# A change to a kernel

A Trainium2 kernel in raw Bass. Each change is traced through the code before it is run; then its result is given, and at the end why.

## The inputs

From the reference program:

~~~python
kernel_name = 'mk_recurrent_d2_jaxref_r8_d0f701'
~~~

The reference program's inputs, by name, type and shape:

~~~text
L0_attn_q: float32 [2, 1024, 256]
L0_attn_Wq: float32 [256, 2048]
L0_attn_bq: float32 [2048]
L0_attn_Wk: float32 [256, 128]
L0_attn_bk: float32 [128]
L0_attn_Wv: float32 [256, 128]
L0_attn_bv: float32 [128]
L0_attn_Wo: float32 [2048, 256]
L0_attn_bo: float32 [256]
L0_ffn_router_weight: float32 [64, 256]
L0_ffn_e_bias: float32 [64]
L0_ffn_w_gate: float32 [64, 256, 88]
L0_ffn_w_up: float32 [64, 256, 88]
L0_ffn_w_down: float32 [64, 88, 256]
L0_ffn_sh_gate: float32 [256, 88]
L0_ffn_sh_up: float32 [256, 88]
L0_ffn_sh_down: float32 [88, 256]
L1_attn_weight_qkv: float32 [384, 256]
L1_attn_weight_proj: float32 [256, 256]
L1_ffn_w_fc: float32 [1024, 256]
L1_ffn_w_proj: float32 [256, 1024]
~~~

## The kernel

This version passes the check below. Parts that the changes do not touch are left out, as marked.

~~~python
from contextlib import ExitStack
import concourse.bass as bass
from concourse import mybir
F32 = mybir.dt.float32
F16 = mybir.dt.float16
I32 = mybir.dt.int32
I16 = mybir.dt.int16
ACT = mybir.ActivationFunctionType
ALU = mybir.AluOpType
AX = mybir.AxisListType
P = 128
BATCH, SEQ, D = 2, 1024, 256
NTOK = BATCH * SEQ
NT = NTOK // P
KH = D // P
HQ, DH = 16, 128
NE, FF, TOPK, GROUPS, TOPG = 64, 88, 8, 8, 4
PER_G = NE // GROUPS
# ... lines 19 to 21 left out
REP1 = NH1 // NKV1
GS1 = (REP1 + 2) * HD1
QKV1 = NKV1 * GS1
FF1 = 4 * D
# ... lines 26 to 29 left out
NG = NE // GE
# ... lines 31 to 33 left out
A_BITS, A_BASE = 0x0FF0, 0x0F00
XR = 8
WG = 2
# ... lines 37 to 64 stand in the diff
KV1 = NKV1 * HD1
LAST = NP - 1
AHEAD = 3
WSCALE = 256.0
QKV_PARTS = ((slice(0, REP1 * HD1), WSCALE * 0.5 / HD1 ** 0.5), (slice(REP1 * HD1, GS1), WSCALE))
def build(nc, q, router, Wkv, Wo, shared, sd, wgu_d, wdn_d, wqkv, wpo, wpo4, wfc, wpj, out):
    x_v = q.rearrange("p (t d) -> p t d", d=D)
    out_v = out.rearrange("b (t p) d -> p (b t) d", p=P)
    tok_d = nc.dram_tensor("tok_d", (NTOK + P, D + NE), F32, kind="Internal").ap()
# ... lines 74 to 76 left out
    with ExitStack() as ctx:
# ... lines 78 to 82 left out
        def bk_(i):
            return two[i // 2][:, (i % 2) * 512:(i % 2) * 512 + 512]
        x = sb("x", [P, NT, D])
        xr = sb("xr", [P, NT, D + NE])
        xn, s_sig = xr[:, :, 0:D], xr[:, :, D:D + NE]
# ... lines 88 to 90 left out
        wfcT = sb("wfcT", [P, KH, FF1], F16)
        wpjT = sb("wpjT", [P, FF1 // P, D], F16)
        wqT_hi = sb("wqT_hi", [P, KH, QKV1], F16)
        wqT_lo = sb("wqT_lo", [P, KH, QKV1], F16)
        wpoT = sb("wpoT", [P, KH, D])
        wpoS = [sb(f"wpoS{i}", [P, D]) for i in range(2)]
        WoS = sb("WoS", [P, D])
        router_s = sb("router_s", [P, KH * NE + NE])
        rwT = router_s[:, 0:KH * NE].rearrange("p (k e) -> p k e", k=KH)
        eb_b = router_s[:, KH * NE:KH * NE + NE]
        shared_s = sb("shared_s", [P, 2 * KH * FF + D])
        sgu = shared_s[:, 0:2 * KH * FF].rearrange("p (m k f) -> p m k f", m=2, k=KH)
        bo_b = shared_s[:, 2 * KH * FF:2 * KH * FF + D]
# ... lines 104 to 115 left out
        gwv = sb("gwv", [P, 2])
        thr = sb("thr", [P, 2])
        nthr = sb("nthr", [P, 2])
# ... lines 119 to 125 left out
        idxE = sb("idxE", [P, NE], I32)
        nmax = sb("nmax", [P, NT])
        rsum = sb("rsum", [P, NT])
        rinv = sb("rinv", [P, NT])
# ... lines 130 to 138 stand in the diff
        F = sb("F", [P, 14848])
        zero = F[:, 0:ZW0]
        def f_te(at):
            return F[:, at:at + 1024].rearrange("p (t e) -> p t e", t=NT)
# ... lines 143 to 158 left out
        Wk_s, Wv_s = [Wkv_s[:, 256 * i:256 * i + 256].rearrange("p (k n) -> p k n", k=KH) for i in range(2)]
# ... lines 160 to 163 left out
        sdn = F[0:FF, 14402:14658]
# ... lines 165 to 169 left out
        wfc_s, wpj_s = F[:, 0:2048], F[:, 2048:4096]
        wqkv_s = F[:, 4096:4864].rearrange("p (k n) -> p k n", k=KH)
        wpo4_s = F[:, 10752:11776]
        tern_tmp = F[:, 8704:10752]
        acc1 = F[:, 10752:14848].rearrange("p (t d) -> p t d", t=NT)
        oT = [F[:, 8128 + UW * i:8128 + UW * i + UW] for i in range(2)]
        at = [0]
        def l1(n):
            at[0] += n
            assert at[0] <= 10752, at
            return F[:, at[0] - n:at[0]]
        xh = [l1(GT * D).rearrange("p (q d) -> p q d", q=GT) for _ in range(2)]
        xT_hi, xT_lo = [l1(GT * D // 2).bitcast(F16).rearrange("p (k n) -> p k n", k=KH) for _ in range(2)]
# ... lines 183 to 185 left out
        pr = l1(D).rearrange("p (g r d) -> p g r d", r=REP1, d=HD1)
# ... lines 187 to 194 left out
        wgu = [w[:, 0:704].rearrange("p (e k n) -> p e k n", e=WG, k=KH) for w in ring]
        wdn = [w[0:FF, 704:1216].rearrange("p (e n) -> p e n", e=WG) for w in ring]
        xg = [W[:, 3648 + 320 * r:3968 + 320 * r] for r in range(7)] + [F[:, 7808:8128]]
        xgT = [W[:, 5888 + 256 * r:6144 + 256 * r].rearrange("p (k n) -> p k n", k=KH) for r in range(2)]
        hT = [W[0:FF, 6400 + 128 * r:6528 + 128 * r] for r in range(2)]
        eth = [W[:, 6656 + 128 * r:6656 + 128 * r + FF] for r in range(2)]
# ... lines 201 to 222 left out
        ld_w1 = sem("ld_w1")
        ld_wo = sem("ld_wo")
        ld_w2 = sem("ld_w2")
        ld_sh = sem("ld_sh")
        ld_e = [sem(f"ld_e{r}") for r in range(WR)]
        consts, ident_ready, zero_ready = sem("consts"), sem("ident_ready"), sem("zero_ready")
        pool_seq = sem("pool_seq")
        wos_done = sem("wos_done")
# ... lines 231 to 238 left out
        kv_ps, kv_ready, vt_ps, v_hi_ready, v_ready, gsum_ready, gw_ps, gw_ready, tern_ready, wq_hi_ready, wq_lo_ready = [sem(n) for n in (
# ... lines 240 to 243 left out
        sgu_ps, stanh_ready, shT_ready, sdn_ps, sy_ready, acc_init = [sem(n) for n in (
# ... lines 245 to 266 left out
        def heads(a):
            return a.unsqueeze(2).to_broadcast([P, NKV1, REP1, HD1])
# ... lines 269 to 276 left out
        def q_cols(w, cols):
            return w[:, :, :].rearrange("p k (g c) -> p (k g) c", c=GS1)[:, :, cols]
        def root_cols(p):
            return slice(0 if p + 2 < NP else 2 * GT, 3 * GT if p >= 0 else 2 * GT)
        block = ctx.enter_context(nc.Block())
        @block.sync
        def _(sp):
            for c in range(4):
                sp.dma_start(x[:, 4 * c:4 * c + 4, :], x_v[:, 4 * c:4 * c + 4, :]).then_inc(ld_x[c], 16)
                if c == 0:
                    sp.dma_start(router_s[:, :], router).then_inc(ld_w0, 16)
            sp.dma_start(Wkv_s, Wkv).then_inc(ld_kv, 16)
            sp.dma_start(A[:, 4096:8192], Wo).then_inc(ld_wo, 16)
            def clear(i):
                sp.dma_start(acc_d[i].rearrange("(p t) d -> p (t d)", p=P).rearrange("p (r z) -> p r z", z=ZW0),
                             zero.unsqueeze(1).to_broadcast([P, (NTOK + P) * D // P // ZW0, ZW0])).then_inc(acc_init, 16)
            def load_experts(g):
                r = g % WR
                sp.dma_start(ring[r][:, 0:704], wgu_d[g]).then_inc(ld_e[r], 16)
                sp.dma_start(ring[r][0:FF, 704:1216], wdn_d[g]).then_inc(ld_e[r], 16)
            sp.wait_ge(zero_ready, 1)
            clear(0)
            for h in range(2):
                sp.wait_ge(xn_ready, HT * h + HT)
                sp.wait_ge(sig_ready, h + 1)
                sp.dma_start(tok_v[:, HT * h:HT * h + HT, :], xr[:, HT * h:HT * h + HT, :]).then_inc(xn_stored, 16)
                if h == 0:
                    sp.dma_start(tok_d[NTOK:NTOK + P, :], xr[:, 0, :]).then_inc(xn_stored, 16)
                    sp.dma_start(shared_s[:, :], shared).then_inc(ld_sh, 16)
                    sp.dma_start(sdn, sd).then_inc(ld_sh, 16)
# ... lines 307 to 309 left out
            for g in range(2, WR):
                load_experts(g)
# ... lines 312 to 328 stand in the diff
            sp.wait_ge(y_ps, NE)
            sp.wait_ge(y_added[0], 16 * (NE // 2))
            load_acc(0, 0)
            load_acc(0, 1)
            sp.wait_ge(y_added[1], 16 * (NE // 2))
# ... lines 334 to 338 left out
            for p in range(NP):
                if p < LAST:
                    sp.wait_ge(out_ready, p + 1)
                for q_ in range(GT):
                    t = p + NP * q_
                    if p == LAST:
                        sp.wait_ge(out_last, q_ + 1)
                    sp.dma_start(out_v[:, t, :], x[:, t, :]).then_inc(out_stored, 16)
            sp.wait_ge(out_stored, 16 * NT)
        @block.gpsimd
        def _(pool):
            step = [0]
            def then(ins):
                step[0] += 1
                ins.then_inc(pool_seq, 1)
                pool.wait_ge(pool_seq, step[0])
# ... lines 355 to 366 left out
            then(pool.affine_select(out=before16[:, :], in_=before16[:, :], compare_op=ALU.is_gt, fill=-1.0,
# ... lines 368 to 372 left out
            def root(c):
                cols = slice(4 * c, 4 * c + 4)
                pool.wait_ge(ln1_var, c + 1)
                pool.tensor_tensor(rstd[:, cols], lnv[:, cols], expo[:, 0:4], ALU.pow).then_inc(ln1_pow, 1)
# ... lines 377 to 422 left out
            def add_shared(p):
                pool.tensor_tensor(pair(tot, p), pair(tot, p), pair(xn, p), ALU.add).then_inc(acc_ready, 1)
# ... lines 425 to 428 left out
            def add_gated(p):
# ... lines 430 to 433 left out
                pool.tensor_tensor(pair(x, p), pair(x, p), tg[p % 2], ALU.add).then_inc(x1_ready, 1)
            def weigh(p):
# ... lines 436 to 438 left out
                pool.tensor_tensor(tdv.rearrange("p (g r d) -> p g r d", r=REP1, d=HD1), heads(dkv[:, :, HD1:2 * HD1]),
                                   td[:, :].rearrange("p (g r) -> p g r", r=REP1).unsqueeze(3)
                                   .to_broadcast([P, NKV1, REP1, HD1]), ALU.mult).then_inc(tdv_ready, 1)
            def finish(p):
                pool.wait_ge(s1_used, GT * p + GT)
                pool.tensor_tensor(pair(x, p), pair(x, p), zu, ALU.add).then_inc(out_ready, 1)
# ... lines 445 to 470 left out
        def _(sc):
            step = [0]
            def then(ins):
                step[0] += 1
                ins.then_inc(act, 1)
                sc.wait_ge(act, step[0])
# ... lines 477 to 479 left out
            sc.activation(warm[:, :], warm[:, :], ACT.Tanh)
            def norm(t):
                sc.wait_ge(rstd_ready, t // 4 + 1)
                sc.activation(xn[:, t, :], x[:, t, :], ACT.Identity, bias=nmr[:, t:t + 1], scale=rstd[:, t:t + 1])\
                    .then_inc(xn_ready, 1)
            def take_xT(t):
                sc.wait_ge(xT_ps, t + 1)
                sc.activation(xT[:, t, :, :], bk_(t % 2)[:, 0:D].rearrange("p (k n) -> p k n", k=KH), ACT.Copy)\
                    .then_inc(xT_ready, 1)
            def take_tanh(h):
                sc.wait_ge(logits_ps, h + 1)
                sc.activation(s_sig[:, HT * h:HT * h + HT, :], bk_(2 + h).rearrange("p (t e) -> p t e", t=HT), ACT.Tanh,
                              scale=0.5).then_inc(tanh_ready, 1)
            def sigmoid(h):
                sc.wait_ge(sc_ready, h + 1)
                sc.activation(s_sig[:, HT * h:HT * h + HT, :], s_sig[:, HT * h:HT * h + HT, :], ACT.Copy, bias=0.5, scale=0.5)\
# ... lines 496 to 507 left out
            def take_k(c):
                sc.wait_ge(kv_ps, 2 * c + 1)
                sc.activation(kT[:, 512 * c:512 * c + 512], bk_(4 + 2 * (c % 2)), ACT.Identity, bias=bks[:, 0:1],
                              scale=1.0 / DH).then_inc(kv_ready, 1)
            def take_vT(c):
                sc.wait_ge(kv_ps, 2 * c + 2)
                sc.activation(vT[:, 512 * c:512 * c + 512], bk_(5 + 2 * (c % 2)), ACT.Identity, bias=bvc, scale=1.0)\
                    .then_inc(kv_ready, 1)
            def take_v(c):
                sc.wait_ge(vt_ps, c + 1)
                sc.activation(v_hi[:, 4 * c:4 * c + 4, :], bk_(c % 2).rearrange("p (t d) -> p t d", t=4), ACT.Copy)\
                    .then_inc(v_hi_ready, 1)
            def number(g, t0, t1):
                sc.wait_ge(hot_a_ready, g + 1)
                for t in range(t0, t1):
                    sc.activation(hot_a[:, t], hot_a[:, t], ACT.Copy, scale=tid[:, t:t + 1]).then_inc(tid_ready, 1)
# ... lines 524 to 534 left out
            number(0, 0, ACT_T // 2)
            take_vT(3)
            number(0, ACT_T // 2, ACT_T)
# ... lines 538 to 554 stand in the diff
                sc.activation(v_i[:, 1], pos(1).rearrange("p (e t) -> p t e", t=NT), ACT.Copy).then_inc(pos_act, 1)
                sc.activation(v_i[:, 2:4], bk_(0).rearrange("p (g e t) -> p g t e", g=2, t=NT), ACT.Copy).then_inc(pos_act, 1)
            def exps(t):
                sc.wait_ge(nmax_ready, t + 1)
                if t >= 2:
                    sc.wait_ge(pT_ps, 2 * (t - 1))
                sc.activation(probs[t % 2], two[2][:, :], ACT.Exp, bias=nmax[:, t:t + 1], scale=1.0,
                              accum_out=rsum[:, t:t + 1]).then_inc(probs_ready, 1)
            def high_probs(t, h):
                sc.wait_ge(pT_ps, 2 * t + h + 1)
                if t >= 2:
                    sc.wait_ge(o_ps, t // 2)
                sc.activation(pT_hi[:, 4 * h:4 * h + 4, P * (t % 2):P * (t % 2) + P], bk_(0).rearrange("p (i j) -> p i j", i=4), ACT.Copy)\
                    .then_inc(pT_hi_ready, 1)
            def take_oT(u):
                sc.wait_ge(o_ps, u + 1)
                if u >= 2:
                    sc.wait_ge(wo_ps, 2 * u - 2)
# ... lines 573 to 585 stand in the diff
                    sc.wait_ge(gu_ps, n - 1)
                sc.activation(xgT[n % 2], bk_(2)[:, 0:D].rearrange("p (k n) -> p k n", k=KH), ACT.Copy)\
                    .then_inc(xgT_ready, 1)
            def take_h(n):
# ... lines 590 to 592 left out
                sc.activation(hT[n % 2], hT_bank[n % 2], ACT.Copy).then_inc(hT_ready, 1)
            turn(0)
            for n in range(NE):
                if n + 1 < NE:
                    turn(n + 1)
                sc.wait_ge(gu_ps, n + 1)
                if n >= 2:
                    sc.wait_ge(h_ready, n - 1)
                sc.activation(eth[n % 2], gu[n % 2][:, 0:FF], ACT.Tanh, scale=0.5).then_inc(gtanh_ready, 1)
                if n:
# ... lines 603 to 613 stand in the diff
                if n in NUMBER_AT:
# ... lines 615 to 621 stand in the diff
                                      accum_out=gsum[:, m:m + 1]).then_inc(gsum_ready, 1)
                        sc.wait_ge(gsum_ready, m + 1)
                if n == SUM_AT:
# ... lines 625 to 631 stand in the diff
            take_h(NE - 1)
            take_oT(NT // 2 - 1)
            sc.activation(warm[:, :], warm[:, :], ACT.Gelu)
            def gate(p):
# ... lines 636 to 641 left out
                elif p > 2:
                    sc.wait_ge(x1_ready, p - 2)
                for q_ in range(GT):
                    t = p + NP * q_
                    sc.activation(tg[p % 2][:, q_, :], tot[:, t, :], ACT.Tanh, scale=half_rden[:, t:t + 1]).then_inc(gate_ready, 1)
            def high_x(p):
# ... lines 648 to 651 left out
                sc.activation(xT_hi, bk_(0).rearrange("p (k n) -> p k n", k=KH), ACT.Copy).then_inc(xT_hi_ready, 1)
            def take_kv(p):
# ... lines 654 to 658 left out
                sc.activation(kv0[p % 2], old, ACT.Copy, scale=kvscale[p % 2][:, 0:1])
                sc.activation(own[p % 2][:, 0], old[:, :, HD1:2 * HD1], ACT.Copy, scale=kvscale[p % 2][:, 0:1])\
                    .then_inc(kv_ready1, 1)
            def gelu(p, j):
                n = FC * p + j
                sc.wait_ge(fc_ps, n + 1)
                sc.activation(fc_bank(n), fc_bank(n), ACT.Gelu, scale=gwv[:, 0:1]).then_inc(gelu_ready, 1)
                sc.wait_ge(gelu_ready, n + 1)
            def high(p, j):
                if p >= 2:
                    sc.wait_ge(z_ps, p - 1)
                sc.activation(hiT[p % 2][:, 512 * j:512 * j + 512], fc_bank(FC * p + j), ACT.Copy).then_inc(hi_ready, 1)
# ... lines 671 to 680 left out
            def half_tanh(p):
# ... lines 682 to 684 left out
                sc.activation(td[:, :], dif[:, :], ACT.Tanh, scale=kvscale[p % 2][:, 1:2]).then_inc(td_ready, 1)
            def take_attT(p):
                sc.wait_ge(attT_ps, p + 1)
                sc.activation(attT, bk_(6)[:, 0:3 * P].rearrange("p (k n) -> p k n", k=3), ACT.Copy).then_inc(attT_ready, 1)
            def gate2(p):
# ... lines 690 to 692 left out
                for q_ in range(GT):
                    sc.activation(tz[:, q_, :], z_bank(q_)[:, 0:D], ACT.Tanh, scale=zhalf[p % 2][:, q_:q_ + 1])\
# ... lines 695 to 715 left out
        def _(ve):
            step = [0]
            def mark(ins):
                step[0] += 1
                ins.then_inc(dve, 1)
                return step[0]
            def then(ins):
                ve.wait_ge(dve, mark(ins))
            def inverse(c):
                cols = slice(4 * c, 4 * c + 4)
                y = rstd[:, cols]
# ... lines 727 to 729 left out
                else:
                    ve.wait_ge(ln1_pow, c)
                    then(ve.tensor_tensor(lnt[:, cols], y, y, ALU.mult))
                    then(ve.scalar_tensor_tensor(out=lnt[:, cols], in0=lnt[:, cols], scalar=-0.5, in1=lnv[:, cols], op0=ALU.mult,
                                                 op1=ALU.mult))
                    then(ve.scalar_tensor_tensor(out=y, in0=lnt[:, cols], scalar=1.5, in1=y, op0=ALU.add, op1=ALU.mult))
                ve.scalar_tensor_tensor(out=nmr[:, cols], in0=mv[:, cols, 0], scalar=-1.0, in1=y, op0=ALU.mult, op1=ALU.mult)\
                    .then_inc(rstd_ready, 1)
            for c in range(4):
# ... lines 739 to 747 left out
                ve.tensor_scalar(lnv[:, 4 * c:4 * c + 4], mv[:, 4 * c:4 * c + 4, 1], EPS_LN, None, ALU.add).then_inc(ln1_var, 1)
            ve.wait_ge(ld_w0, 16)
            ve.tensor_scalar(eb_b, eb_b, 2.0, 1.0, ALU.mult, ALU.add).then_inc(bks_ready, 1)
            ve.wait_ge(ld_kv, 16)
            ve.tensor_scalar(bks[:, :], bkc, 1.0 / DH, None, ALU.mult).then_inc(bks_ready, 1)
# ... lines 753 to 764 stand in the diff
                ts = slice(HT * h, HT * h + HT)
                ve.wait_ge(tanh_ready, h + 1)
                ve.wait_ge(bks_ready, 2)
                ve.tensor_tensor(s_sc[:, ts, :], s_sig[:, ts, :], eb_b.unsqueeze(1).to_broadcast([P, HT, NE]), ALU.add)\
# ... lines 769 to 784 left out
                then(ve.tensor_tensor(gsp[:, ts, 0:GROUPS], t_hi3.rearrange("p (t g) j -> p t (g j)", t=HT),
                                      t_lo3.rearrange("p (t g) j -> p t (g j)", t=HT), ALU.add))
# ... lines 787 to 798 left out
                then(ve.tensor_scalar(flat(s_masked[:, ts, :]), flat(s_masked[:, ts, :]), 0.0, None, ALU.add))
# ... lines 800 to 805 left out
            def select(g0, g1):
                es = slice(GE * g0, GE * g1)
                then(ve.tensor_scalar(sel16[:, es, :], s_rep[:, :, es].rearrange("p t e -> p e t"), BIG / 2, None, ALU.is_ge))
                ve.tensor_tensor_scan(cum16[:, es, :].rearrange("p e t -> p (e t)"), keep16[:, es, :].rearrange("p e t -> p (e t)"),
                                      sel16[:, es, :].rearrange("p e t -> p (e t)"), 0.0, ALU.mult, ALU.add).then_inc(sel_ready, 1)
# ... lines 811 to 813 left out
            def low_v(c):
                ve.wait_ge(v_hi_ready, c + 1)
                ve.tensor_tensor(v_lo[:, 4 * c:4 * c + 4, :], bk_(c % 2).rearrange("p (t d) -> p t d", t=4),
                                 v_hi[:, 4 * c:4 * c + 4, :], ALU.subtract).then_inc(v_ready, 1)
            def head_sum(i):
                if i == 0:
                    ve.wait_ge(ld_wo, 16)
                cols = slice(D // 4 * i, D // 4 * i + D // 4)
                ve.tensor_reduce(WoS[:, cols], Wo_s.rearrange("p h n -> p n h")[:, cols, :], AX.X, ALU.add).then_inc(wos_done, 1)
# ... lines 823 to 825 left out
            def take_projected(t):
                ve.wait_ge(wo_ps, t - t % 2 + 2)
                u = ORDER[t]
                then(ve.scalar_tensor_tensor(out=s0[:, u, :], in0=bk_(1)[:, D * (1 - t % 2):D * (1 - t % 2) + D], scalar=rinv[:, t:t + 1], in1=bo_b,
                                             op0=ALU.mult, op1=ALU.add))
                ve.tensor_scalar(s0[:, u, :], s0[:, u, :], rden[:, u:u + 1], None, ALU.mult).then_inc(s0_ready, 1)
            def low_probs(t, h):
                ve.wait_ge(pT_hi_ready, 2 * t + h + 1)
                cols = slice(P * (t % 2), P * (t % 2) + P)
                ve.tensor_tensor(pT_lo[:, 4 * h:4 * h + 4, cols], bk_(0).rearrange("p (i j) -> p i j", i=4),
                                 pT_hi[:, 4 * h:4 * h + 4, cols], ALU.subtract).then_inc(pT_lo_ready, 1)
# ... lines 837 to 855 stand in the diff
                mark(ve.tensor_scalar(flat_g(a_i), flat_g(v_i[:, g]), A_BITS, None, ALU.bitwise_and))
                then(ve.tensor_scalar(flat_g(b_i), flat_g(v_i[:, g]), SB - 1, None, ALU.bitwise_and))
# ... lines 858 to 879 left out
            def spread_slots(g):
# ... lines 881 to 883 left out
                then(ve.tensor_reduce(slotR[:, :], slot_m, AX.X, ALU.add))
# ... lines 885 to 887 left out
            def take_indices(g):
                ve.wait_ge(idx_ps, g + 1)
                got = slot_out(g)[:, 0:GE]
                then(ve.tensor_scalar(empty[:, :], got, 0.5, trash[:, 0:1], ALU.is_lt, ALU.mult))
                ve.scalar_tensor_tensor(out=idxE[:, GE * g:GE * g + GE], in0=got, scalar=-1.0, in1=empty[:, :],
                                        op0=ALU.add, op1=ALU.add).then_inc(idxE_ready, 1)
# ... lines 894 to 896 left out
            hot_high(0)
            hot_low(0, SB)
# ... lines 899 to 918 stand in the diff
                then(ve.reciprocal(rden[:, :], den[:, :]))
                ve.tensor_scalar(half_rden[:, :], rden[:, :], 0.5, None, ALU.mult).then_inc(den_ready, 1)
# ... lines 921 to 931 left out
            def thresholds():
                ve.wait_ge(gw_ready, 1)
                mark(ve.tensor_scalar(gwc[:, :], gwv[:, 1:2], 0.5 / FF1, None, ALU.mult))
# ... lines 935 to 955 stand in the diff
                ve.wait_ge(gtanh_ready, n + 1)
                if n >= 2:
                    ve.wait_ge(hT_ps, n - 1)
                then(ve.scalar_tensor_tensor(out=h[n % 2], in0=eth[n % 2], scalar=1.0, in1=gu[n % 2][:, 0:FF],
                                             op0=ALU.add, op1=ALU.mult))
                ve.tensor_tensor(h[n % 2], h[n % 2], gu[n % 2][:, FF:2 * FF], ALU.mult).then_inc(h_ready, 1)
                if n >= 2:
                    put(n - 2)
                if n in PRODUCT_AT:
                    shared_product(PRODUCT_AT[n])
                if n in HOT_AT:
                    later_table(*HOT_AT[n])
                if n in SPREAD_AT:
# ... lines 969 to 976 stand in the diff
                    top(0)
                for step_ in beside(n):
                    attention_step(*step_)
# ... lines 980 to 988 stand in the diff
                ve.wait_ge(cs_ps, 1)
                ve.memset(wpj2[:, :, D:D + 1], 1.0)
                ve.scalar_tensor_tensor(out=wpj2[:, :, 0:D], in0=wpjT[:, :, :], scalar=float(FF1),
                                        in1=bk_(2)[:, 0:D].unsqueeze(1).to_broadcast([P, FF1 // P, D]), op0=ALU.mult,
                                        op1=ALU.subtract).then_inc(wpj2_ready, 1)
            def newton(p):
# ... lines 995 to 999 left out
                then(ve.scalar_tensor_tensor(out=y, in0=t_, scalar=1.5, in1=y, op0=ALU.add, op1=ALU.mult))
            def first_total(p):
                ve.wait_ge(acc_ld[p], 32)
                then(ve.tensor_tensor(pair(tot, p), pair(tot, p), pair(acc1, p), ALU.add))
                ve.tensor_tensor(pair(tot, p), pair(tot, p), pair(xn, p), ALU.add).then_inc(tot_first, 1)
# ... lines 1005 to 1007 left out
            def first_sum():
                ve.wait_ge(silu_first, 1)
                ve.tensor_tensor(pair(x, 0), pair(x, 0), tg[0], ALU.add).then_inc(x1_first, 1)
            def silu(p):
# ... lines 1012 to 1014 left out
                ve.scalar_tensor_tensor(out=tg[p % 2], in0=tg[p % 2], scalar=1.0, in1=pair(s0, p), op0=ALU.add, op1=ALU.mult)\
                    .then_inc(silu_ready if p >= 2 else silu_first, 1)
            def moments(p):
# ... lines 1018 to 1028 left out
                mark(ve.tensor_scalar(nv[:, 0:GT], var, EPS_LN, None, ALU.add))
                ve.wait_ge(dve, step[0])
                ins = ve.tensor_scalar(nv[:, GT:2 * GT], var, 1.0 + EPS_Q, EPS_Q * EPS_LN, ALU.mult, ALU.add)
# ... lines 1032 to 1036 left out
            def normalise(p):
                if p >= 2:
                    ve.wait_ge(xT1_ps, p - 1)
                for q_ in range(GT):
                    ve.tensor_scalar(xh[p % 2][:, q_, :], x[:, p + NP * q_, :], mv1[:, q_, 0:1], ny[:, GT + q_:GT + q_ + 1],
                                     ALU.subtract, ALU.mult).then_inc(xh_ready, 1)
# ... lines 1043 to 1051 left out
            def products(p):
                new = bk_(1)[:, 0:QKV1].rearrange("p (g c) -> p g c", g=NKV1)
                scale = kvscale[p % 2][:, 1:2]
# ... lines 1055 to 1059 left out
                ve.scalar_tensor_tensor(out=own[p % 2][:, 1], in0=new[:, :, GS1 - HD1:GS1], scalar=scale,
                                        in1=own[p % 2][:, 0], op0=ALU.mult, op1=ALU.add).then_inc(own_ready, 1)
# ... lines 1062 to 1064 left out
            def score_difference(p):
                ve.wait_ge(prod_ready, p + 1)
                ve.tensor_reduce(dif[:, :].rearrange("p (g r) -> p g r", r=REP1), pr, AX.X, ALU.add).then_inc(dif_ready, 1)
            def low(p, j):
# ... lines 1069 to 1073 left out
                cols = slice(512 * j, 512 * j + 512)
                ve.tensor_tensor(loT[p % 2][:, cols], fc_bank(n), hiT[p % 2][:, cols], ALU.subtract).then_inc(lo_ready, 1)
            def sum_squares(p):
# ... lines 1077 to 1079 left out
                ve.tensor_reduce(sq1, sq.rearrange("p (j t b) -> p t j b", j=FC, b=2), AX.XY, ALU.add).then_inc(sqsum_ready, 1)
            def spreads(p):
# ... lines 1082 to 1086 left out
                ve.scalar_tensor_tensor(out=nv[:, 2 * GT:3 * GT], in0=st3[:, 1, :], scalar=EPS_Q, in1=msq[:, :],
                                        op0=ALU.add, op1=ALU.subtract).then_inc(v_in, 1)
# ... lines 1089 to 1093 left out
            def silu2(p):
                if p:
                    ve.wait_ge(out_ready, p)
                for q_ in range(GT):
                    ve.wait_ge(ztanh_ready, GT * p + q_ + 1)
                    ve.scalar_tensor_tensor(out=zu[:, q_, :], in0=tz[:, q_, :], scalar=1.0, in1=z_bank(q_)[:, 0:D],
                                            op0=ALU.add, op1=ALU.mult).then_inc(zu_ready, 1)
# ... lines 1101 to 1157 left out
        def _(pe):
            pe.wait_ge(ident_ready, 1)
            def logits(t):
                pe.wait_ge(xT_ready, t + 1)
                for k in range(KH):
                    ins = pe.matmul(bk_(2 + t // 8)[:, NE * (t % 8):NE * (t % 8) + NE], xT[:, t, k, :], rwT[:, k, :],
                                    start=(k == 0), stop=(k == KH - 1))
                if t % 8 == 7:
                    ins.then_inc(logits_ps, 1)
            for t in range(NT):
# ... lines 1168 to 1170 left out
                for k in range(KH):
# ... lines 1172 to 1179 left out
            def turn_v(c):
# ... lines 1181 to 1183 left out
                for t in range(4):
                    at = P * (4 * c + t)
                    ins = pe.transpose(bk_(c % 2)[:, P * t:P * t + P], vT[:, at:at + P], ident[:, :])
                ins.then_inc(vt_ps, 1)
            def keys(c):
                if c >= 2:
                    pe.wait_ge(kv_ready, 2 * (c - 1) - 1)
                for k in range(KH):
                    ins = pe.matmul(bk_(4 + 2 * (c % 2)), Wk_s[:, k, :], xT[:, 4 * c:4 * c + 4, k, :], start=(k == 0),
                                    stop=(k == KH - 1))
                ins.then_inc(kv_ps, 1)
            def values(c):
                if c >= 2:
                    pe.wait_ge(kv_ready, 2 * (c - 1))
                for k in range(KH):
# ... lines 1199 to 1211 stand in the diff
                if 2 * c + j:
# ... lines 1213 to 1219 stand in the diff
                es = slice(GE * g0, GE * g1)
                out_ = bk_(0) if g1 - g0 == 2 else pos(g0)
                pe.matmul(out_, before16[:, :], sel16[:, es, :].rearrange("p e t -> p (e t)"), start=True, stop=False)
# ... lines 1223 to 1249 left out
            pe.wait_ge(kv_ready, 8)
            slots(0)
            indices(0)
# ... lines 1253 to 1259 stand in the diff
                positions(1, 2)
                positions(2, 4).then_inc(pos_ps, 1)
            def score(t):
                if t:
                    pe.wait_ge(probs_ready, t)
                else:
                    pe.wait_ge(shT_ready, NT // SC)
                for h in range(2):
                    at = (ORDER[t] // NP) * SEQ + 512 * h
                    rows = slice(P * ORDER[t], P * ORDER[t] + P)
                    ins = pe.matmul(two[2][:, 512 * h:512 * h + 512], vT[:, rows], kT[:, at:at + 512],
# ... lines 1271 to 1279 left out
                    ins = pe.transpose(bk_(0)[:, P * i:P * i + P], probs[t % 2][:, 512 * h + P * i:512 * h + P * i + P],
                                       ident[:, :])
                ins.then_inc(pT_ps, 1)
# ... lines 1283 to 1289 stand in the diff
                pe.wait_ge(pT_lo_ready, 4 * u + 4)
                if u:
                    pe.wait_ge(s0_ready, 2 * u)
# ... lines 1293 to 1299 left out
                ins.then_inc(o_ps, 1)
            def attention_step(t, step):
# ... lines 1302 to 1314 stand in the diff
                pe.wait_ge(xg_ld[n % XR], 16 * (n // XR + 1))
                if n:
                    pe.wait_ge(xgT_ready, n)
                for k in range(KH):
# ... lines 1319 to 1321 left out
            def up(n):
                pe.wait_ge(xgT_ready, n + 1)
                r = (n // WG) % WR
                pe.wait_ge(ld_e[r], 32 * (n // WG // WR + 1))
                if n >= 2:
                    pe.wait_ge(hT_ready, n - 1)
                for k in range(KH):
                    ins = pe.matmul(gu[n % 2], xgT[n % 2][:, k, :],
                                    wgu[r][:, n % WG, k, :], start=(k == 0), stop=(k == KH - 1))
# ... lines 1331 to 1334 left out
            def down(n):
# ... lines 1336 to 1338 left out
                pe.matmul(bk_(3)[:, 0:D], hT[n % 2], wdn[(n // WG) % WR][:, n % WG, :], start=True, stop=True)\
# ... lines 1340 to 1342 left out
            for n in range(NE):
                if n + 1 < NE:
# ... lines 1345 to 1348 left out
                if n == SUM_AT:
                    pe.wait_ge(gsum_ready, 2)
                    pe.wait_ge(y_ready, n - 2)
                    pe.matmul(bk_(3)[:, 0:2], ones[:, :], gsum[:, :], start=True, stop=True).then_inc(gw_ps, 1)
                    pe.wait_ge(gw_ready, 1)
                if n >= 2:
                    down(n - 2)
                if n == POS_AT:
                    later_positions()
                    pe.wait_ge(pos_act, 2)
# ... lines 1359 to 1365 stand in the diff
                    indices(TURN_AT[n])
                if n == START - 1:
                    score(0)
                for step_ in beside(n):
                    attention_step(*step_)
# ... lines 1371 to 1377 stand in the diff
            ins.then_inc(cs_ps, 1)
            project0(NT - 2)
            project0(NT - 1)
            def turn_x(p):
# ... lines 1382 to 1384 left out
                for q_ in range(GT):
                    for k in range(KH):
                        at = PW * k + P * q_
                        ins = pe.transpose(bk_(0)[:, at:at + P], xh[p % 2][:, q_, P * k:P * k + P], ident[:, :])
                ins.then_inc(xT1_ps, 1)
            def qkv(p):
# ... lines 1391 to 1393 left out
                for q_, cols, width in ((1, slice(0, QKV1), GS1), (0, slice(QKV1, 512), 2 * HD1)):
                    i = 0
                    for k in range(KH):
                        for part, w in ((xT_hi, wqT_hi), (xT_lo, wqT_hi), (xT_hi, wqT_lo)):
                            rhs = w[:, k, :].rearrange("p (g c) -> p g c", c=GS1)[:, :, GS1 - width:GS1]
                            ins = pe.matmul(bk_(1)[:, cols], part[:, k, P * q_:P * q_ + P], rhs, start=(i == 0), stop=(i == 5))
                            i += 1
                ins.then_inc(qkv_ps, 1)
            def fc(p, j):
# ... lines 1403 to 1406 left out
                for c in (2 * j, 2 * j + 1):
                    to = fc_bank(n)[:, PW * (c % 2):PW * (c % 2) + PW]
                    for i, (k, part) in enumerate((k, part) for k in range(KH) for part in (xT_hi, xT_lo)):
                        ins = pe.matmul(to, wfcT[:, k, P * c:P * c + P], part[:, k, :], start=(i == 0), stop=(i == 3))
                ins.then_inc(fc_ps, 1)
            def turn_att(p):
# ... lines 1413 to 1417 left out
                for k in range(KH):
                    ins = pe.transpose(bk_(6)[:, P + P * k:2 * P + P * k], tdv[:, P * k:P * k + P], ident[:, :])
                ins.then_inc(attT_ps, 1)
            def project(p):
# ... lines 1422 to 1426 left out
                for k in range(KH):
                    ins = pe.matmul(bk_(6)[:, D:2 * D], attT[:, 1 + k, :], wpoT[:, k, :], start=False, stop=(k == KH - 1))
                ins.then_inc(s1_ps, 1)
            def down1(p, j):
# ... lines 1431 to 1434 left out
                for q_ in range(GT):
                    for c in (2 * j, 2 * j + 1):
                        at = PW * c + P * q_
# ... lines 1438 to 1471 left out
def lay_out(inputs):
# ... lines 1473 to 1477 left out
    return {
# ... lines 1479 to 1486 left out
        "wpo4": _np.tile(a["L1_attn_weight_proj"].T.reshape(NKV1, REP1, HD1, D).transpose(0, 2, 1, 3).reshape(KV1, REP1 * D),
# ... lines 1488 to 1505 left out
~~~

## The check

Each version is built for the chip and then run in the instruction-level simulator with its race detector on. The run must end, and the outputs must be finite and agree with the reference within bounds. A version can fail by a data race, a semaphore race, a deadlock, NaN or inf, wrong values, a read of memory that it has not written, or a refusal by the build. The simulator fills memory that was never written with NaN and refuses most reads of bytes that still belong to an earlier tile.

## Change 1, to the kernel above

~~~diff
--- before.py
+++ after.py
@@ -37,28 +37,32 @@
 WR = 5
 YS = 4
 STEPS = 4
-START = 17
+START, END = 15, 62
 BESIDE = NT * STEPS
 ACT_T = 8
-SUM_AT, TERN_AT = 34, (38, 44, 50, 56)
+SUM_AT, TERN_AT = 34, (37, 39, 42, 44, 47, 49, 52, 54)
 ZW0 = 544
 SC = 4
-DOWN_AT = {1: (0, 0), 2: (0, 1), 5: (1, 0), 6: (1, 1), 9: (2, 0), 10: (2, 1), 13: (3, 0), 14: (3, 1)}
-UP_AT = {3: 1, 7: 2, 11: 3}
-PRODUCT_AT = {4: 1, 8: 2, 12: 3}
-POS_AT = 1
-HOT_AT = {2: (1, 0), 3: (1, 1), 4: (1, 2), 7: (2, 0), 8: (2, 1), 9: (2, 2), 13: (3, 0), 14: (3, 1), 15: (3, 2)}
-NUMBER_AT = {2: (1, 0), 3: (1, 1), 7: (2, 0), 8: (2, 1), 13: (3, 0), 14: (3, 1)}
-SLOTS_AT, SPREAD_AT, TURN_AT, TAKE_AT = {6: 1, 12: 2, 17: 3}, {7: 1, 13: 2, 18: 3}, {8: 1, 14: 2, 19: 3}, {9: 1, 15: 2, 20: 3}
-DEN_AT, WEIGH_AT = 10, (18, 20, 22, 24)
+UP_AT = {0: (0, 0), 1: (0, 1), 3: (1, 0), 4: (1, 1), 6: (2, 0), 7: (2, 1), 9: (3, 0), 10: (3, 1)}
+GATE_AT = {2: 0, 5: 1, 8: 2, 11: 3}
+PRODUCT_AT = {2: 0, 5: 1, 8: 2, 11: 3}
+DOWN_AT = {3: (0, 0), 4: (0, 1), 6: (1, 0), 7: (1, 1), 9: (2, 0), 10: (2, 1), 12: (3, 0), 13: (3, 1)}
+OUT_AT = {4: (0, 0), 5: (0, 1), 7: (1, 0), 8: (1, 1), 10: (2, 0), 11: (2, 1), 13: (3, 0), 14: (3, 1)}
+POS_AT = 0
+HOT_AT = {1: (1, 0), 3: (1, 1), 4: (1, 2), 7: (2, 0), 9: (2, 1), 10: (2, 2), 13: (3, 0), 14: (3, 1), 15: (3, 2)}
+NUMBER_AT = {2: (1, 0), 3: (1, 1), 8: (2, 0), 9: (2, 1), 14: (3, 0), 15: (3, 1)}
+SLOTS_AT, SPREAD_AT, TURN_AT, TAKE_AT = {5: 1, 11: 2, 16: 3}, {6: 1, 12: 2, 17: 3}, {7: 1, 13: 2, 18: 3}, {8: 1, 14: 2, 19: 3}
+HEADS_AT = (16, 18, 20, 21)
+PICK_AT, DEN_AT, WEIGH_AT = 6, 19, (22, 23, 25, 27)
+W1_AT, W2_AT = (9, 10, 11, 12), (14, 15, 16, 17)
 NP = NT // 2
 GT = 2
-WAT = 41
+WAT, LOW_AT = 46, (47, 51, 57)
 ORDER = [NP * b + 2 * p + i for p in range(NP // 2) for b in range(BATCH) for i in range(2)]
 UW = 2 * P
 def beside(n):
-    done, now = (n - START) * BESIDE // (NE - START), (n + 1 - START) * BESIDE // (NE - START)
-    return [(k // STEPS, k % STEPS) for k in range(max(done, 0), max(now, 0))]
+    done, now = [min(max(m - START, 0) * BESIDE // (END - START), BESIDE) for m in (n, n + 1)]
+    return [(k // STEPS, k % STEPS) for k in range(done, now)]
 FC = 4
 PW = GT * P
 ZW = D + 8
@@ -130,9 +134,7 @@
         A = sb("A", [P, 8192])
         xT = A[:, 0:4096].rearrange("p (t k n) -> p t k n", t=NT, k=KH)
         Wo_s = A[:, 4096:8192].rearrange("p (h n) -> p h n", h=HQ)
-        sh_t = [A[0:FF, 5632 + 512 * i:6144 + 512 * i] for i in range(2)]
-        sh_a = A[0:FF, 6656:7168]
-        sh_h = [A[0:FF, 7168 + 512 * i:7680 + 512 * i] for i in range(2)]
+        sh_t, sh_h = [[A[0:FF, 1024 * c + 512 * i:1024 * c + 512 * i + 512] for c in range(NT // SC)] for i in range(2)]
         probs = [A[:, 1024 * i:1024 * i + 1024] for i in range(2)]
         pT_hi, pT_lo = [A[:, 2048 + 1024 * i:3072 + 1024 * i].bitcast(F16).rearrange("p (i j) -> p i j", i=8) for i in range(2)]
         s0 = A[:, 4096:8192].rearrange("p (t d) -> p t d", t=NT)
@@ -312,17 +314,22 @@
             for g in range(WR, NE // WG):
                 sp.wait_ge(y_ps, WG * (g - WR + 1))
                 load_experts(g)
-                if g - WR in (9, 11):
-                    m = (g - WR - 9) // 2
-                    if m == 0:
+                if g - WR in W1_AT:
+                    m, c = divmod(W1_AT.index(g - WR), 2)
+                    if g - WR == W1_AT[0]:
                         sp.wait_ge(acc_init, 2 * 16)
                         sp.wait_ge(den_ready, 1)
-                    sp.dma_start((wfc_s, wpj_s)[m], (wfc, wpj)[m]).then_inc(ld_w1, 16)
-                if g - WR == 13:
+                    for cols in (slice(FF1 * c, FF1 * c + FF1 // 2), slice(FF1 * c + FF1 // 2, FF1 * c + FF1)):
+                        sp.dma_start((wfc_s, wpj_s)[m][:, cols], (wfc, wpj)[m][:, cols]).then_inc(ld_w1, 16)
+                if g - WR == W2_AT[0]:
                     sp.wait_ge(slot_ps, NG)
                     sp.dma_start(wqkv_s.rearrange("p k n -> p (k n)"), wqkv).then_inc(ld_w2, 16)
+                if g - WR == W2_AT[1]:
                     sp.dma_start(wpoT[:, :, :].rearrange("p k n -> p (k n)"), wpo).then_inc(ld_w2, 16)
-                    sp.dma_start(wpo4_s, wpo4).then_inc(ld_w2, 16)
+                if g - WR in W2_AT[2:]:
+                    h = W2_AT[2:].index(g - WR)
+                    cols = slice(FF1 // 2 * h, FF1 // 2 * h + FF1 // 2)
+                    sp.dma_start(wpo4_s[:, cols], wpo4[:, cols]).then_inc(ld_w2, 16)
             def load_acc(i, p):
                 sp.dma_start(pair((tot, acc1)[i], p), acc_v[i][:, 0:NT, :].rearrange("p (s i) d -> p s i d", s=2)[:, :, p, :])\
                     .then_inc(acc_ld[p], 16)
@@ -538,17 +545,13 @@
             take_v(2)
             take_v(3)
             def shared_gate(c):
-                sc.wait_ge(sgu_ps, c + 1)
-                if c >= 2:
-                    sc.wait_ge(shT_ready, c - 1)
-                sc.activation(sh_t[c % 2], bk_(4)[0:FF, :], ACT.Tanh, scale=0.5).then_inc(stanh_ready, 1)
+                sc.wait_ge(sgu_ps, 2 * c + 2)
+                sc.activation(sh_t[c], bk_(4)[0:FF, :], ACT.Tanh, scale=0.5).then_inc(stanh_ready, 1)
             def shared_out(c, j):
                 sc.wait_ge(sdn_ps, 2 * c + j + 1)
                 t = SC * c + 2 * j
                 sc.activation(xn[:, t:t + 2, :], bk_(0).rearrange("p (t d) -> p t d", t=2), ACT.Copy, scale=0.5)\
                     .then_inc(sy_ready, 1)
-            sc.wait_ge(wos_done, 4)
-            shared_gate(0)
             sc.wait_ge(xn_stored, 3 * 16)
             def take_positions():
                 sc.wait_ge(pos_ps, 2)
@@ -573,13 +576,14 @@
                 sc.activation(oT[u % 2], bk_(1)[:, 0:UW], ACT.Copy).then_inc(oT_ready, 1)
             def attention_step(t, step):
                 if step == 0:
+                    high_probs(t, 0)
+                elif step == 1:
                     if t % 2 == 0 and t:
                         take_oT(t // 2 - 1)
-                    high_probs(t, 0)
                 elif step == 2:
                     high_probs(t, 1)
-                    if t + 1 < NT:
-                        exps(t + 1)
+                elif t + 1 < NT:
+                    exps(t + 1)
             def turn(n):
                 sc.wait_ge(xgT_ps, n + 1)
                 if n >= 2:
@@ -603,11 +607,11 @@
                     take_h(n - 1)
                 if n == POS_AT:
                     take_positions()
-                if n in DOWN_AT:
-                    shared_out(*DOWN_AT[n])
-                if n in UP_AT:
-                    shared_gate(UP_AT[n])
-                if n == START - 1:
+                if n in OUT_AT:
+                    shared_out(*OUT_AT[n])
+                if n in GATE_AT:
+                    shared_gate(GATE_AT[n])
+                if n == START:
                     exps(0)
                 for step_ in beside(n):
                     attention_step(*step_)
@@ -615,7 +619,7 @@
                     g, half = NUMBER_AT[n]
                     number(g, ACT_T // 2 * half, ACT_T // 2 * (half + 1))
                 if n == SUM_AT - 2:
-                    sc.wait_ge(ld_w1, 32)
+                    sc.wait_ge(ld_w1, 8 * 16)
                     sc.wait_ge(slot_ps, NG)
                     for m, w in enumerate((wfc_s, wpj_s)):
                         sc.activation(tern_tmp, w, ACT.Abs,
@@ -625,7 +629,7 @@
                     sc.wait_ge(gw_ps, 1)
                     sc.activation(gwv[:, :], bk_(3)[:, 0:2], ACT.Copy, scale=1.0 / (FF1 * D)).then_inc(gw_ready, 1)
                 if n == WAT:
-                    sc.wait_ge(ld_w2, 48)
+                    sc.wait_ge(ld_w2, 4 * 16)
                     for cols, scale in QKV_PARTS:
                         sc.activation(q_cols(wqT_hi, cols), q_cols(wqkv_s, cols), ACT.Copy, scale=scale).then_inc(wq_hi_ready, 1)
                     sc.activation(wpoT[:, :, :], wpoT[:, :, :], ACT.Copy, scale=0.5).then_inc(wpo_ready, 1)
@@ -753,12 +757,8 @@
             inverse(3)
             def shared_product(c):
                 ve.wait_ge(stanh_ready, c + 1)
-                if c:
-                    ve.wait_ge(shT_ready, c)
-                then(ve.scalar_tensor_tensor(out=sh_a, in0=sh_t[c % 2], scalar=1.0, in1=bk_(4)[0:FF, :], op0=ALU.add, op1=ALU.mult))
-                if c >= 2:
-                    ve.wait_ge(sdn_ps, 2 * (c - 1))
-                ve.tensor_tensor(sh_h[c % 2], sh_a, bk_(5)[0:FF, :], ALU.mult).then_inc(shT_ready, 1)
+                then(ve.scalar_tensor_tensor(out=sh_h[c], in0=sh_t[c], scalar=1.0, in1=bk_(4)[0:FF, :], op0=ALU.add, op1=ALU.mult))
+                ve.tensor_tensor(sh_h[c], sh_h[c], bk_(5)[0:FF, :], ALU.mult).then_inc(shT_ready, 1)
             def flat(a):
                 return a.rearrange("p t e -> p (t e)")
             def route(h):
@@ -837,19 +837,19 @@
             def attention_step(t, step):
                 if step == 0:
                     low_probs(t, 0)
+                    if t % 2 and t > 1:
+                        take_projected(t - 2)
                 elif step == 1:
                     if t + 1 < NT:
                         top(t + 1)
                 elif step == 2:
                     low_probs(t, 1)
-                    if t % 2 == 0 and t:
-                        take_projected(t - 2)
                 elif step == 3:
                     ve.wait_ge(probs_ready, t + 1)
                     then(ve.tensor_scalar(rsum[:, t:t + 1], rsum[:, t:t + 1], 2.0, None, ALU.mult))
                     then(ve.reciprocal(rinv[:, t:t + 1], rsum[:, t:t + 1]))
                     if t % 2 == 0 and t:
-                        take_projected(t - 1)
+                        take_projected(t - 2)
             def flat_g(a):
                 return a.rearrange("p t e -> p (t e)")
             def masks(g):
@@ -899,20 +899,17 @@
             number(0)
             low_v(0)
             low_v(1)
-            head_sum(0)
             spread_slots(0)
             take_indices(0)
             low_v(2)
             low_v(3)
-            for i in range(1, 4):
-                head_sum(i)
             select(1, NG)
             ve.wait_ge(ld_sh, 2 * 16)
             ve.tensor_scalar(bo_b, bo_b, 0.5, None, ALU.mult)
-            shared_product(0)
-            def weights_sum():
+            def chosen_weights():
                 ve.wait_ge(sig_ready, 2)
                 then(ve.scalar_tensor_tensor(out=s_w, in0=s_rep, scalar=BIG / 2, in1=s_sig, op0=ALU.is_ge, op1=ALU.mult))
+            def weights_sum():
                 then(ve.tensor_reduce(den[:, :], s_w, AX.X, ALU.add))
                 then(ve.tensor_scalar(den[:, :], den[:, :], 1e-20, None, ALU.add))
                 then(ve.tensor_scalar(den[:, :], den[:, :], 1.0 / ROUTE_SCALE, None, ALU.mult))
@@ -935,21 +932,23 @@
                 then(ve.tensor_scalar(thr[:, :], gwv[:, :], EPS_Q, 0.5, ALU.add, ALU.mult))
                 then(ve.tensor_scalar(nthr[:, :], thr[:, :], -1.0, None, ALU.mult))
             def ternarise(m, c):
-                w = (wfc_s, wpj_s)[m][:, FF1 * c:FF1 * c + FF1]
-                to = (wfcT, wpjT)[m][:, :, :].rearrange("p k n -> p (k n)")[:, FF1 * c:FF1 * c + FF1]
-                then(ve.tensor_scalar(tern_tmp[:, 0:FF1], w, nthr[:, m:m + 1], None, ALU.is_lt))
-                ins = ve.scalar_tensor_tensor(out=to, in0=w, scalar=thr[:, m:m + 1], in1=tern_tmp[:, 0:FF1], op0=ALU.is_gt,
-                                              op1=ALU.subtract)
-                ins.then_inc(tern_ready, 1)
-                ve.wait_ge(tern_ready, 2 * m + c + 1)
+                cols = slice(FF1 // 2 * c, FF1 // 2 * c + FF1 // 2)
+                w = (wfc_s, wpj_s)[m][:, cols]
+                to = (wfcT, wpjT)[m][:, :, :].rearrange("p k n -> p (k n)")[:, cols]
+                then(ve.tensor_scalar(tern_tmp[:, 0:FF1 // 2], w, nthr[:, m:m + 1], None, ALU.is_lt))
+                ve.scalar_tensor_tensor(out=to, in0=w, scalar=thr[:, m:m + 1], in1=tern_tmp[:, 0:FF1 // 2], op0=ALU.is_gt,
+                                        op1=ALU.subtract).then_inc(tern_ready, 1)
+                ve.wait_ge(tern_ready, 4 * m + c + 1)
+            by_head = wpo4_s.rearrange("p (r n) -> p n r", r=REP1)
             def low_weights():
                 ve.wait_ge(wq_hi_ready, 2)
                 for cols, scale in QKV_PARTS:
                     ve.scalar_tensor_tensor(out=q_cols(wqT_lo, cols), in0=q_cols(wqkv_s, cols), scalar=scale,
                                             in1=q_cols(wqT_hi, cols), op0=ALU.mult, op1=ALU.subtract).then_inc(wq_lo_ready, 1)
-                ve.wait_ge(ld_w2, 48)
-                by_head = wpo4_s.rearrange("p (r n) -> p n r", r=REP1)
+            def both_heads():
+                ve.wait_ge(ld_w2, 4 * 16)
                 ve.tensor_reduce(wpoS[0][0:KV1, :], by_head[0:KV1], AX.X, ALU.add).then_inc(wpo_ready, 1)
+            def own_heads():
                 then(ve.tensor_reduce(wpoS[1][KV1:2 * KV1, :], by_head[KV1:2 * KV1], AX.X, ALU.add))
                 ve.tensor_scalar(wpoS[1][KV1:2 * KV1, :], wpoS[1][KV1:2 * KV1, :], 0.5, None, ALU.mult).then_inc(wpo_ready, 1)
             for n in range(NE):
@@ -969,8 +968,12 @@
                     spread_slots(SPREAD_AT[n])
                 if n in TAKE_AT:
                     take_indices(TAKE_AT[n])
+                if n == PICK_AT:
+                    chosen_weights()
                 if n == DEN_AT:
                     weights_sum()
+                if n in HEADS_AT:
+                    head_sum(HEADS_AT.index(n))
                 if n in WEIGH_AT:
                     shared_weighed(4 * WEIGH_AT.index(n), 4 * WEIGH_AT.index(n) + 4)
                 if n == START - 1:
@@ -980,9 +983,13 @@
                 if n == SUM_AT + 2:
                     thresholds()
                 if n in TERN_AT:
-                    ternarise(*divmod(TERN_AT.index(n), 2))
-                if n == WAT + 1:
+                    ternarise(*divmod(TERN_AT.index(n), 4))
+                if n == LOW_AT[0]:
                     low_weights()
+                if n == LOW_AT[1]:
+                    both_heads()
+                if n == LOW_AT[2]:
+                    own_heads()
             for n in range(NE - 2, NE):
                 put(n)
             def centre_weights():
@@ -1199,13 +1206,12 @@
                     ins = pe.matmul(bk_(5 + 2 * (c % 2)), Wv_s[:, k, :], xT[:, 4 * c:4 * c + 4, k, :], start=(k == 0),
                                     stop=(k == KH - 1))
                 ins.then_inc(kv_ps, 1)
-            def shared_up(c):
+            def shared_up(c, m):
                 if c:
                     pe.wait_ge(shT_ready, c)
-                for m in range(2):
-                    for k in range(KH):
-                        ins = pe.matmul(bk_(4 + m)[0:FF, :], sgu[:, m, k, :], xT[:, SC * c:SC * c + SC, k, :], start=(k == 0),
-                                        stop=(k == KH - 1))
+                for k in range(KH):
+                    ins = pe.matmul(bk_(4 + m)[0:FF, :], sgu[:, m, k, :], xT[:, SC * c:SC * c + SC, k, :], start=(k == 0),
+                                    stop=(k == KH - 1))
                 ins.then_inc(sgu_ps, 1)
             def shared_down(c, j):
                 pe.wait_ge(shT_ready, c + 1)
@@ -1213,7 +1219,7 @@
                     pe.wait_ge(sy_ready, 2 * c + j)
                 for i in range(2):
                     at = P * (2 * j + i)
-                    ins = pe.matmul(bk_(0)[:, D * i:D * i + D], sh_h[c % 2][:, at:at + P], sdn, start=True,
+                    ins = pe.matmul(bk_(0)[:, D * i:D * i + D], sh_h[c][:, at:at + P], sdn, start=True,
                                     stop=True)
                 ins.then_inc(sdn_ps, 1)
             def positions(g0, g1):
@@ -1253,7 +1259,6 @@
             turn_v(2)
             turn_v(3)
             pe.wait_ge(ld_sh, 2 * 16)
-            shared_up(0)
             def later_positions():
                 pe.wait_ge(sel_ready, 2)
                 pe.wait_ge(v_ready, 4)
@@ -1283,7 +1288,7 @@
             def project0(t):
                 pe.wait_ge(oT_ready, t // 2 + 1)
                 if t == 0:
-                    pe.wait_ge(wos_done, 4)
+                    pe.wait_ge(wos_done, len(HEADS_AT))
                 pe.matmul(bk_(1)[:, D * (1 - t % 2):D * (1 - t % 2) + D], oT[t // 2 % 2][:, P * (t % 2):P * (t % 2) + P], WoS[:, :],
                           start=True, stop=True).then_inc(wo_ps, 1)
             def attend(u):
@@ -1302,13 +1307,13 @@
                 if step == 0:
                     turn_probs(t, 0)
                 elif step == 1:
-                    if t % 2 == 0 and t:
-                        project0(t - 2)
-                        project0(t - 1)
                     if t + 1 < NT:
                         score(t + 1)
                 elif step == 2:
                     turn_probs(t, 1)
+                    if t % 2 == 0 and t:
+                        project0(t - 2)
+                        project0(t - 1)
                 elif t % 2:
                     attend(t // 2)
             def turn(n):
@@ -1359,7 +1364,7 @@
                 if n in DOWN_AT:
                     shared_down(*DOWN_AT[n])
                 if n in UP_AT:
-                    shared_up(UP_AT[n])
+                    shared_up(*UP_AT[n])
                 if n in SLOTS_AT:
                     slots(SLOTS_AT[n])
                 if n in TURN_AT:
@@ -1371,7 +1376,7 @@
             turn_h(NE - 1)
             for n in range(NE - 2, NE):
                 down(n)
-            pe.wait_ge(tern_ready, 4)
+            pe.wait_ge(tern_ready, 8)
             pe.wait_ge(xgT_ready, NE)
             for c in range(FF1 // P):
                 ins = pe.matmul(bk_(2)[:, 0:D], ones16[:, :], wpjT[:, c, :], start=(c == 0), stop=(c == FF1 // P - 1))
~~~

### Trace

1. The diff, in order.
- Constants: START 15, END 62, the new tables UP/GATE/PRODUCT/DOWN/OUT, POS_AT 0, HOT/NUMBER/SLOTS/SPREAD/TURN/TAKE shifted, HEADS_AT, PICK_AT, DEN_AT 19, eight TERN entries, W1_AT/W2_AT, WAT 46, LOW_AT; `beside` clamps.
- `sh_t`, `sh_h` move to A columns 0:4096; `sh_a` goes.
- SP: `ld_w1` gets eight DMAs, `ld_w2` four.
- ACT: `shared_gate` waits `sgu_ps` 2c+2; the `wos_done` wait goes; the attention steps are re-dealt; `exps(0)` is at START.
- DVE: product in place, `take_projected` moved, `head_sum` in the loop, `chosen_weights` split off, `ternarise` halved, `low_weights` split.
- PE: `shared_up(c, m)`, `project0` at step 2, `tern_ready` 8.

2. Shared buffers. Chunk c of xT is tiles 4c..4c+3, 256 columns each: A 1024c..1024c+1024. `sh_t[c]` takes the first half and `sh_h[c]` the second. Is xT still being read? `shared_up(c,m)` increments `sgu_ps` once per m, so `sgu_ps` 2c+2 means both m of chunk c are finished; for c=0 that is 2, for c=3 it is 8. Keys, values and logits are earlier PE matmuls, which complete in program order. The DVE writes `sh_h[c]` only after `stanh_ready` c+1. Closed by `sc.wait_ge(sgu_ps, 2 * c + 2)`.

3. When does attention reuse A 0:4096? `probs[0]` is first written by `exps(0)` at ACT n=15. ACT has passed `shared_out(3,1)` at n=14, which waits for `sdn_ps` 8, so every `sh_h` read is over. `pT_hi` comes later on ACT, and `pT_lo` follows `pT_hi_ready`. Bank 0 is then free as well, since `turn_probs(0,0)` needs `probs_ready` 1. Banks 4 and 5: `score(0)` at PE n=14 waits for `shT_ready` 4, given at DVE n=11. No overlap.

4. Shared schedule, for deadlock. Chunk 0: UP at n=0,1; gate and product at n=2; DOWN at 3,4; OUT at 4,5. UP(1,0) at n=3 waits `shT_ready` 1 (DVE n=2). DOWN(0,1) at PE n=4 waits `sy_ready` 1, given by OUT(0,0) at ACT n=4. Does ACT need anything PE issues later? Before OUT, ACT needs `xgT_ps` 6, `gu_ps` 5 and the take of h 3. The issuing lines 1345-1348 are left out, but they precede this place, where at n=0 PE also waits on `pos_act` from the same ACT slot. Chunk 2: UP 6,7, gate 8, DOWN 9,10, OUT 10,11. Chunk 3: UP 9,10, gate 11, DOWN 12,13, OUT 13,14. Each wait points to an earlier or same-slot item.

5. Positions at n=0. PE needs `sel_ready` 2 and `v_ready` 4; `select(1, NG)` and `low_v(3)` are before the DVE loop. ACT n=0 waits for `pos_ps` 2, and PE then waits for `pos_act` 2. HOT(1,0) is at DVE n=1. Bank 0 was last read by earlier V work, covered by `v_ready` 4. Resolved.

6. Tables. Group 1: HOT 1,3,4; NUMBER 2,3; SLOTS 5; SPREAD 6; TURN 7; TAKE 8. Group 2: HOT 7,9,10; NUMBER 8,9; SLOTS 11; then 12,13,14. Group 3: HOT 13,14,15; NUMBER 14,15; SLOTS 16; then 17,18,19. Each stage trails its producer, and the next group's HOT trails the previous SLOTS (7 after 5, 13 after 11).

7. Wo. `Wo_s` and `s0` share A 4096:8192. Does `take_projected(0)` clobber an unsummed weight? It is k=11; `beside` reaches 12 when (m-15)*64/47 is at least 12, m=24, so n=23. The last `head_sum` is at n=21 on the same engine. It is also fenced by `wos_done` 4, which PE needs for `project0(0)` (k=10, n=23), whose `wo_ps` the DVE awaits. The old sh buffers no longer lie in this range, so the removed ACT wait guarded nothing left.

8. Attention steps. DVE takes 0 at t=2 step 3, 1 at t=3 step 0, then 2 at t=4 step 3, up to 12 at t=14 and 13 at t=15 step 0. `attend(u)` at t=2u+1 step 3 needs `s0_ready` 2u: for u=1 takes 0 and 1, for u=7 takes 0..13. All are present. `project0` pair at t=2 step 2 needs `oT_ready` 1 from ACT step 1, which needs `o_ps` 1 from t=1 step 3. `take_projected(t-2)` at step 3 waits `wo_ps` t. `exps(t+1)` at step 3 precedes both `turn_probs(t+1,0)` and `score(t+2)`. `oT[u%2]` is guarded by `wo_ps` 2u-2. Bank 1 passes attend, copy, project, take through waits. At n=61 `beside` ends at 64; n=62, 63 give nothing.

9. Could bank 1 or F 8128:8640 collide with slot work, now that attention is earlier? `attend(0)` is k=7, n=20, and waits `pT_lo_ready` 4, from DVE n=20, after `take_indices(3)` and `weights_sum` at n=19. `take_oT(0)` follows. Ordered even if the hidden views overlap.

10. Denominator. `s_w` is written at n=6 and reduced at n=19, where it used to be consumed at once. Does a temporary such as `slot_m` share its columns? The layout lines 143-158 are left out; nothing printed shows an overlap. `rden` at n=19 precedes its first use by `take_projected` at n=23. SP's `den_ready` wait comes at g=14, after `y_ps` 20, reached about PE n=21, so it holds nothing up.

11. Loads. W1: four slots of two DMAs, 8*16=128, covering 0:2048 in 512s for each matrix, m=0 at 9,10 and m=1 at 11,12; the last needs `y_ps` 26, well before ACT n=32. W2: 1+1+2=4 DMAs=64; the last at g=22 needs `y_ps` 36, before ACT n=46. Both waits ask for the full total, so partial completions cannot meet them.

12. Ternarise: indices 0..7 give m=0,1 and c=0..3; waits run 1..8; thresholds at n=36 precede n=37. PE asks 8. `wpo_ready` still gets three increments: ACT n=46, DVE 51 and 57. `own_heads` follows the `ld_w2` wait in `both_heads`. Low weights at 47 follow WAT 46.

13. Weighing: no counted wait is unmet and no printed overlap is unordered. The riskiest new access is ACT's overlay of `sh_t[c]` on xT, closed by `sgu_ps` 2c+2; the residual doubt is the longer life of `s_w` in unprinted columns. The forecast is a pass.

Verdict before the run: it passes the check (chance of passing: 78 in 100).

### Result

The version deadlocked.

~~~text
DeadlockException: Deadlock detected!
simulate(): machine quiescent with 5 timeline(s) still parked — deadlock:
  Core 0: PE waits for ACT, ACT waits for PE.
  Core 0: PE is stuck at I-5183 (EventSemaphore, just before kernel.py:1344): gw_ready (Sem146) is 0 and must be >= 1. ACT I-1559 (Activation, kernel.py:630) would add 1, but comes 2 instructions after I-1556, where ACT is stuck.
  Core 0: ACT is stuck at I-1556 (EventSemaphore, just before kernel.py:570): pT_ps (Sem196) is 13 and must be >= 14. PE I-5193 (Matmult, kernel.py:1285) would add 1, but comes 8 instructions after I-5183, where PE is stuck; 18 more instructions would add to it.
  Core 0: SP is stuck at I-143 (DMACopy, kernel.py:297): y_ps (Sem181) is 32 and must be >= 34. PE I-5184 (Matmult, kernel.py:1344) would add 1, but comes 1 instruction after I-5183, where PE is stuck; 31 more instructions would add to it.
  Core 0: DVE is stuck at I-3134 (EventSemaphore, just before kernel.py:927): y_ps (Sem181) is 32 and must be >= 33. PE I-5184 (Matmult, kernel.py:1344) would add 1, but comes 1 instruction after I-5183, where PE is stuck; 31 more instructions would add to it.
  Core 0: PL is stuck at I-634 (EventSemaphore, just before kernel.py:423): y_ready (Sem182) is 32 and must be >= 33. DVE I-3135 (TensorScalarPtr, kernel.py:927) would add 1, but comes 1 instruction after I-3134, where DVE is stuck; 31 more instructions would add to it.
~~~

## Trying a fix

PE waits at n = SUM_AT = 34 for `gw_ready` 1, before it reaches `beside(34)`. ACT's copy that adds it stands after ACT's own `beside(34)`. With START 15 and END 62, `beside(34)` runs from 19*64//47 = 25 to 20*64//47 = 27, so k = 25 and 26. k = 26 is t = 6, step 2: `high_probs(6, 1)` waits for `pT_ps` 14, which PE's `turn_probs(6, 1)` adds only behind the `gw_ready` wait. The old START 17 gave only k = 23, a step 3 on which ACT did nothing. The new START and END line set it off; SP, DVE and PL stand behind PE. A repair must let ACT answer `gw_ps` before any attention step of that slot. Shifting SUM_AT to 33 would meet k = 24, `high_probs(6, 0)`. The other printed mid-slot handshake, `pos_act`, already precedes `beside`.

~~~diff
--- before.py
+++ after.py
@@ -612,4 +612,7 @@
                 if n in GATE_AT:
                     shared_gate(GATE_AT[n])
+                if n == SUM_AT:
+                    sc.wait_ge(gw_ps, 1)
+                    sc.activation(gwv[:, :], bk_(3)[:, 0:2], ACT.Copy, scale=1.0 / (FF1 * D)).then_inc(gw_ready, 1)
                 if n == START:
                     exps(0)
@@ -626,7 +629,4 @@
                                       accum_out=gsum[:, m:m + 1]).then_inc(gsum_ready, 1)
                         sc.wait_ge(gsum_ready, m + 1)
-                if n == SUM_AT:
-                    sc.wait_ge(gw_ps, 1)
-                    sc.activation(gwv[:, :], bk_(3)[:, 0:2], ACT.Copy, scale=1.0 / (FF1 * D)).then_inc(gw_ready, 1)
                 if n == WAT:
                     sc.wait_ge(ld_w2, 4 * 16)
~~~

ACT now needs only `gw_ps` 1 before its attention steps. PE adds that after `gsum_ready` 2, given in ACT slot 32, and `y_ready` 32, already reached in the message. PE then passes `gw_ready`, issues `down(32)` and reaches `turn_probs(6, 1)`. Bank 3 stays fenced by the same waits, and no count changes. The remaining risk is a fault after slot 34 that the deadlock hid, such as in the later loads, the halved ternarising or the attention tail. Chance of passing: 86 in 100.

The patched version passed the check.

The run confirms that the cycle is gone and that no hidden fault follows in the simulator; the patched version was not run on a chip. It cures the fault by order alone, with every wait and table kept. It gives up only that k = 25 may run ahead of the `gw_ps` wait. "before any attention step" is too strict: `take_oT(2)` at k = 25 needs only PE work of earlier slots, so ahead of k = 26 would do.

## Why change 1 failed

The rule is in the code and the message: an engine stopped at a wait issues nothing behind it, so a reply must not stand behind work that the asker issues after its wait. Before the change no rule of order protected these blocks, only the dealing that left ACT idle there. A chip would hang too: the Trainium skill's page "Debugging Trainium Hangs" names unsatisfiable semaphore waits as a cause.

The trace in hindsight. No step visited the SUM_AT slot. Step 8 checked attention waits only against attention increments. Step 12 went straight to "thresholds at n=36 precede n=37" and never opened the `gw_ps`/`gw_ready` exchange. Step 13 then concluded "no counted wait is unmet".

The assumption was that an unchanged handshake stays safe when the steps around it are re-dealt. Step 4's ending, "Each wait points to an earlier or same-slot item", was said of the shared schedule, where it holds, but it is no test for the other exchanges: within one slot, order decides.

The printed code suffices: it shows PE's wait before its `beside` loop and ACT's reply after its own, and the dealing formula gives that slot's steps.

The recounted slots in steps 7 and 9 (n=23 and n=20) and the load totals in step 11 hold.

To carry over. When a change re-deals steps among loop slots, list for each slot with a two-way handshake the order of blocks on both engines, and run the dealing formula for that slot: a wait dealt ahead of one engine's reply must not need work the other issues after waiting for that reply.
